# A change to a kernel

A Trainium2 kernel in raw Bass. Each change is traced through the code before it is run; then its result is given, and at the end why.

## The inputs

From the reference program:

~~~python
kernel_name = 'mk_hybrid_d2_jaxref_r8_a70ec0'
~~~

The reference program's inputs, by name, type and shape:

~~~text
L0_attn_a_hidden_states: float32 [8, 256, 256]
L0_attn_a_Wq: float32 [256, 256]
L0_attn_a_Wk: float32 [256, 256]
L0_attn_a_Wv: float32 [256, 256]
L0_attn_a_Wo: float32 [256, 256]
L0_attn_b_Wq: float32 [256, 256]
L0_attn_b_bq: float32 [256]
L0_attn_b_Wk: float32 [256, 256]
L0_attn_b_bk: float32 [256]
L0_attn_b_Wv: float32 [256, 256]
L0_attn_b_bv: float32 [256]
L0_attn_b_Wo: float32 [256, 256]
L0_attn_b_bo: float32 [256]
L0_ffn_weight: float32 [256, 256]
L0_ffn_scale_weight: float32 [256]
L0_ffn_bias: float32 [256]
L1_attn_a_qkv_w: float32 [768, 256]
L1_attn_a_qkv_norm_w: float32 [256]
L1_attn_a_proj_w: float32 [256, 256]
L1_attn_a_proj_norm_w: float32 [256]
L1_attn_a_norm_w: float32 [256]
L1_attn_a_s: float32 [16]
L1_attn_b_Wq: float32 [256, 256]
L1_attn_b_Wk: float32 [256, 256]
L1_attn_b_Wv: float32 [256, 256]
L1_attn_b_Wo: float32 [256, 256]
L1_attn_b_bo: float32 [256]
L1_attn_b_lq1: float32 [8]
L1_attn_b_lq2: float32 [8]
L1_attn_b_lk1: float32 [8]
L1_attn_b_lk2: float32 [8]
L1_ffn_W1: float32 [1024, 256]
L1_ffn_W2: float32 [256, 1024]
L1_ffn_W3: float32 [1024, 256]
~~~

## The kernel

This version passes the check below. Parts that the changes do not touch are left out, as marked.

~~~python
from contextlib import ExitStack
import concourse.bass as bass
from concourse import mybir
F32 = mybir.dt.float32
F32R = mybir.dt.float32r
ALU = mybir.AluOpType
ACT = mybir.ActivationFunctionType
AX = mybir.AxisListType
P = 128
B = 8
S = 256
C = 256
CT = C // P
TT = S // P
HID = 1024
HT = HID // P
# ... lines 17 to 27 left out
    def __init__(self, name, kind, slots=0, rows=0, groups=0, depth=0, n_max=0, n_exp=0, n_out=0, scale=1.0):
        self.name, self.kind = name, kind
        self.slots, self.rows, self.groups, self.depth = slots, rows, groups, depth
        self.n_max, self.n_exp, self.n_out, self.scale = n_max, n_exp, n_out, scale
ATTN_A0 = dict(slots=2, rows=64, groups=8, depth=16, n_max=8, n_exp=8, n_out=4, scale=0.25)
RET1 = dict(slots=2, rows=64, groups=8, depth=16, n_max=0, n_exp=8, n_out=4)
ATTN_B0 = dict(n_max=2, n_exp=2, n_out=4, scale=0.5)
STAGES = [
    Stage("attn_a0", "narrow", **ATTN_A0),
    Stage("ffn0", "ffn0"),
    Stage("attn_b0", "wide", **ATTN_B0),
    Stage("ffn0", "ffn0"),
    Stage("ret1", "narrow", **RET1),
    Stage("ffn1", "ffn1"),
    Stage("attn_b1", "tokens", scale=8.0 ** -0.5),
    Stage("ffn1", "ffn1"),
]
def increments(st):
    n = dict(stats=TT, meanvar=TT, vareps=1, rstd=1, xn=TT, xT=1, xh=1, xl=1, y=1, xres=1)
    if st.name == "ret1":
        n.update(rstd_sq=1, ms2=1, ms2e=1, r2=1, rr=1, xh=CT)
    if st.name in ("ffn0", "attn_b0", "attn_b1"):
        n.update(xbias=1)
    if st.kind == "ffn1":
        n.update(y=0, up=HT // 2, silu=HT // 2, hid=HT // 2, hh=HT // 2, hl=HT // 2, down=HT // 2, xres=TT)
    if st.kind in ("narrow", "wide"):
        n.update(qp=1, kp=1, vp=1, qh=1, ql=1, kh=1, kl=1, vev=1)
        n.update(scoresT=st.n_exp, probs=st.n_exp, pv=st.n_exp, outT=st.n_out, out_tok=st.n_out,
                 normed=st.n_out, aT=1, ah=1, al=1)
        if st.n_max:
            n.update(scores=st.n_max, rowmax=st.n_max, maxT=1, maxh=1, maxl=1, recip=st.n_out)
    if st.kind == "wide":
        n.update(qh=4, ql=4, kh=CT, kl=CT, pv=4)
    if st.kind == "narrow":
        n.update(qstore=48, kstore=48, qload=16 * st.slots, kload=16 * st.slots)
        if st.n_max:
            n.update(maxrows=32 * st.slots, maxzero=st.slots)
    if st.kind == "tokens":
        n.update(qp=1, kp=1, vp=1, qev=1, kev=1, vev=1, halves=TT * 2 * len(PAIRS), prod=TT * PRODS, summed=TT * PRODS, clamped=TT, smax=TT, less=TT,
# ... lines 67 to 73 stand in the diff
    return n
class Signals:
    def __init__(self, ctx, nc):
        self.per = [increments(st) for st in STAGES]
        names = list(dict.fromkeys(k for n in self.per for k in n))
        self.sem = {k: ctx.enter_context(nc.semaphore(f"s_{k}")) for k in names}
# ... lines 80 to 85 left out
def build(nc, T, out):
    ctx = ExitStack()
    with ctx:
        def sb(name, shape, dt=F32):
            return ctx.enter_context(nc.sbuf_tensor(name, shape, dt))
        def sem(name):
            return ctx.enter_context(nc.semaphore(name))
        sig = Signals(ctx, nc)
        x = sb("x", [P, B, TT * C])
# ... lines 95 to 97 left out
        negs = sb("negs", [P, 16])
        half_pow = sb("half_pow", [P, 32])
        with nc.sbuf_tensor("below", [P, 1024], F32), nc.sbuf_tensor("w2_staged", [P, 2, HT, C], F32R) as w2_staged:
# ... lines 101 to 103 left out
        W = {}
        for n, cols in dict(a0_q=C, a0_k=C, a0_v=C, a0_o=C, f0=C, b0_q=C, b0_k=C, b0_v=C, b0_o=C, w1=HID, w3=HID).items():
# ... lines 106 to 108 left out
        w2_tile = sb("w2", [P, 2, HT, C], F32R)
        W["w2"] = (w2_tile[:, 0], w2_tile[:, 1])
# ... lines 111 to 119 left out
        qkvn, projn, nwb = sb("qkvn", [P, CT]), sb("projn", [P, CT]), sb("nwb", [P, C])
# ... lines 121 to 132 left out
        QT = (sb("QT_h", [P, CT, S], F32R), sb("QT_l", [P, CT, S], F32R))
        KT = (sb("KT_h", [P, CT, S], F32R), sb("KT_l", [P, CT, S], F32R))
# ... lines 135 to 137 left out
        Ks = sb("Ks", [P, 8, S], F32R)
        mx = sb("mx", [P, TT, 32])
        MT = (sb("MT_h", [P, S], F32R), sb("MT_l", [P, S], F32R))
        pr = [sb(f"pr{i}", [P, TT * 512]) for i in range(2)]
        OS = sb("OS", [P, S])
        qt, kt_, vt = (scratch[:, 2048 + n * 512:2560 + n * 512].rearrange("p (t c) -> p t c", t=TT) for n in range(3))
        prods = [pr[0][:], pr[1][:], scratch[:, 0:1024], scratch[:, 1024:2048]]
# ... lines 145 to 148 left out
        ON = sb("ON", [P, TT, C])
        ON2 = sb("ON2", [P, TT, C])
        sq = sb("sq", [P, TT, C])
        sel_raw = sq[:].rearrange("p t c -> p (t c)")
        swb = ON2[:, 0, :]
        ssq, ssqe, hr = sb("ssq", [P, 32]), sb("ssqe", [P, 32]), sb("hr", [P, 32])
        aT = (sb("aT_h", [P, CT, S], F32R), sb("aT_l", [P, CT, S], F32R))
        sg, hf = (q[:].rearrange("p t c -> p (t c)") for q in (ON, ON2))
        hid = [tuple(Qs[:, 512 * n:512 * n + 512].rearrange("p (a t) -> p a t", a=2) for n in (2 * k, 2 * k + 1))
               for k in range(2)]
        r2t, hr0 = sb("r2t", [P, TT]), sb("hr0", [P, 32])
        absw = tmpw.rearrange("p (j n) -> p j n", j=4)
        qd = nc.dram_tensor("q_stack", [2, 3, P, S], F32, kind="Internal").ap()
        kd = nc.dram_tensor("k_stack", [2, 3, P, S], F32, kind="Internal").ap()
        SC = [ctx.enter_context(nc.psum_tensor(f"SC{i}", [P, 1024], F32)) for i in range(2)]
        OT = [ctx.enter_context(nc.psum_tensor(f"OT{i}", [P, 512], F32)) for i in range(2)]
# ... lines 165 to 170 stand in the diff
        raw_first, raw_in = ([sem(f"{q}{n}") for n in range(3)] for q in ("raw_first", "raw_in"))
        w_split, w_step = sem("w_split"), sem("w_step")
        had_ps, w2_h_done, w2_l_done = sem("had_ps"), sem("w2_h_done"), sem("w2_l_done")
# ... lines 174 to 183 stand in the diff
            at, size = ((0, 512), (512, 512), (1024, 2048))[raw_part(n)]
# ... lines 185 to 191 stand in the diff
            if st.name == "ret1":
                return [quarter[n] for n in (2, 3, 2, 3)]
            if st.kind in ("narrow", "wide"):
                return quarter
            return [q[:] for q in ((pa, pb, pa, OT[0]) if st.kind == "tokens" else (OT[0],))]
        def sequences(eng, pieces, back, parts=(), between=None):
# ... lines 198 to 200 left out
            for n in range(len(cuts) - 1):
                with eng.Fori(cuts[n], cuts[n + 1]) as i:
# ... lines 203 to 206 left out
        def is_first(b):
            return isinstance(b, int) and b == 0
        def in_stage(eng, s, i):
            per, base = sig.per[s], sig.base[s]
            apart = eng.engine in (mybir.EngineType.Pool, mybir.EngineType.SP)
            def wait(name, k, alone=apart):
                eng.wait_ge(sig.sem[name], i * per[name] + (base[name] + k))
                if alone:
                    eng.sem_inc(passed, 1)
            def prev(name, alone=apart):
                if name in per:
                    eng.wait_ge(sig.sem[name], i * per[name] + base[name])
                    if alone:
                        eng.sem_inc(passed, 1)
            return wait, prev
        def stage_start(eng, s):
            if s:
                eng.wait_ge(sig.sem["xres"], sig.base[s]["xres"])
        def three(pe, out_ap, left, right, first, last):
            terms = [(a, b) for a in range(len(left)) for b in range(len(right)) if a + b < 2]
            for n, (a, b) in enumerate(terms):
# ... lines 228 to 235 left out
        def stack_q(st):
            return Qs[:, 0:st.groups * st.slots * S].rearrange("p (g s t) -> p g s t", g=st.groups, s=st.slots)
# ... lines 238 to 241 left out
        n_const = 16 * (3 + 4 + 6 + 4)
        block = ctx.enter_context(nc.Block())
        @block.sync
        def _(sp):
            for b in range(B):
# ... lines 247 to 254 stand in the diff
            for dst, src in ((caus[:], T["caus"]), (had_raw[:], T["had"]), (sel_raw, T["sel"])):
                sp.dma_start(dst, src).then_inc(const_in, 16)
            for dst, n in ((bq, "b0_bq"), (bk, "b0_bk"), (qkvn, "r1_qkvn"), (projn, "r1_projn")):
                sp.dma_start(dst[:], T[n]).then_inc(const_in, 16)
            for dst, n in ((bv[:], "b0_bv"), (bo0[:], "b0_bo"), (bo1[:], "b1_bo"), (bf[:], "f0_b"), (swb, "f0_s"), (nwb[:], "r1_nw")):
# ... lines 260 to 266 stand in the diff
            for s, st in enumerate(STAGES):
                if st.kind == "narrow":
                    stage_start(sp, s)
                    sp.wait_ge(stack_clear, cleared(s))
                    D, Qg = st.depth, stack_q(st)
                    def stores(b):
                        wait, prev = in_stage(sp, s, b)
                        for parts, dram, low, store, load in ((QT, qd, "ql", "qstore", "qload"), (KT, kd, "kl", "kstore", "kload")):
                            wait(low, 1)
                            prev(load)
                            for t in range(3):
                                part = (0, 0, 1)[t] if dram is qd else (0, 1, 0)[t]
                                sp.dma_start(dram[:, t, :, :].rearrange("h p t -> p h t"),
                                             parts[part][:].bitcast(F32)).then_inc(sig.sem[store], 16)
                    def loads(b):
                        wait, prev = in_stage(sp, s, b)
                        prev("scoresT")
                        for slot in range(st.slots):
                            r0 = st.rows * slot + 2
                            if slot == 0:
                                wait("qstore", 48)
                            sp.dma_start(Qg[r0:r0 + 3 * D, :, slot, :].bitcast(F32),
                                         qd[slot].rearrange("t (d j) n -> (t d) j n", j=P // D)).then_inc(sig.sem["qload"], 16)
                            if slot == 0:
                                wait("kstore", 48)
                            sp.dma_start(Ks[r0:r0 + 3 * D, :, :].bitcast(F32),
                                         kd[slot].rearrange("t (d j) n -> (t d) j n", j=P // D)).then_inc(sig.sem["kload"], 16)
                    def back(i, ahead):
                        wait, prev = in_stage(sp, s, i)
                        if st.n_max:
                            wait("maxl", 1)
                            wait("scores", st.n_max)
                            for slot in range(st.slots):
                                for part in range(2):
                                    r = st.rows * slot + part
                                    sp.dma_start(Qg[r:r + 1, :, slot, :].bitcast(F32),
                                                 MT[part][8 * slot:8 * slot + 8, :].bitcast(F32)).then_inc(sig.sem["maxrows"], 16)
                        ahead(0)
                        ahead(1)
                    sequences(sp, [stores, loads], back)
                if s == len(STAGES) - 1:
                    with sp.Fori(0, B) as i:
                        wait, prev = in_stage(sp, s, i)
                        wait("xres", sig.per[s]["xres"])
                        sp.dma_start(out[bass.ds(i, 1)].rearrange("a (t p) c -> p (a t) c", p=P),
                                     x[:, bass.ds(i, 1), :].rearrange("p a (t c) -> p (a t) c", t=TT)).then_inc(sig.sem["stored"], 16)
                    sp.wait_ge(sig.sem["stored"], sig.total["stored"])
        @block.gpsimd
        def _(pool):
            steps = 0
            def step(ins):
                nonlocal steps
                steps += 1
# ... lines 320 to 327 stand in the diff
            def prepare(names):
                for n in names:
                    v = raw_view(n)
                    same = [m for m in ORDER if raw_part(m) == raw_part(n)]
                    if n == same[0]:
                        pool.wait_ge(raw_first[raw_part(n)], 16)
                    else:
                        pool.wait_ge(raw_in[raw_part(n)], 16 * same.index(n))
                    h = W[n][0]
                    low = len(W[n]) > 1 and W[n][1]
                    if n == "f0":
                        pool.wait_ge(const_in, n_const)
                        for t in range(CT):
                            step(pool.tensor_tensor(v[:, t, :], v[:, t, :], swb, ALU.mult))
                    if n.startswith("r1"):
                        a = qscale[:, 3:4] if n == "r1_o" else qscale[:, 2:3]
                        pool.wait_ge(q_scales, 2)
                        step(pool.tensor_scalar(v, v, a, 1.0, ALU.mult, ALU.min))
                        step(pool.tensor_scalar(v, v, -1.0, ROUND_MAGIC, ALU.max, ALU.add))
                        step(pool.tensor_scalar(v, v, -ROUND_MAGIC, None, ALU.add))
                    if n == "w2":
                        src, dst = v, tmpw.rearrange("p (t n) -> p t n", t=HT)
                        for stride in (1, 2, 4):
                            sv = src.rearrange("p (a two b) n -> p a two (b n)", two=2, b=stride)
                            dv = dst.rearrange("p (a two b) n -> p a two (b n)", two=2, b=stride)
                            step(pool.tensor_tensor(dv[:, :, 0, :], sv[:, :, 0, :], sv[:, :, 1, :], ALU.add))
                            step(pool.tensor_tensor(dv[:, :, 1, :], sv[:, :, 0, :], sv[:, :, 1, :], ALU.subtract))
                            src, dst = dst, src
                        v = src
                        h, low = w2_raw
                        step(pool.tensor_scalar(v, v, float(HID) ** -0.5, None, ALU.mult))
                    step(pool.tensor_copy(h[:], v))
                    if low:
                        step(pool.tensor_tensor(low[:], v, h[:].bitcast(F32), ALU.subtract))
                    pool.sem_inc(w_split, 1)
                    if n != same[-1]:
                        load_raw(pool, same[same.index(n) + 1], raw_in)
            def cut_mask():
                for h in range(16):
                    pool.wait_ge(mask_exp, h + 1)
                    step(pool.tensor_tensor(mask[:, h, :], mask[:, h, :], caus[:], ALU.mult))
                pool.sem_inc(mask_done, 1)
            def clear_wide():
# ... lines 371 to 384 stand in the diff
                def rstd_of(b):
                    wait, prev = in_stage(pool, s, b)
                    wait("meanvar", TT)
                    pool.tensor_scalar(ve[:], mv[:, :, 1], LN_EPS, None, ALU.add).then_inc(sig.sem["vareps"], 1)
                    wait("vareps", 1)
                    pool.tensor_tensor(rstd[:], ve[:], half_pow[:, 0:TT], ALU.pow).then_inc(sig.sem["rstd"], 1)
                    if st.name == "ret1":
                        wait("ms2", 1)
                        pool.tensor_scalar(ms2e[:], ms2[:], F32_EPS, None, ALU.add).then_inc(sig.sem["ms2e"], 1)
                        wait("ms2e", 1)
                        pool.tensor_tensor(r2[:], ms2e[:], half_pow[:, 0:TT], ALU.pow).then_inc(sig.sem["r2"], 1)
                    if st.name in rowbias:
                        wait("xn", TT)
                        xv = x[:, bass.ds(b, 1), :].rearrange("p a (t c) -> p (a t) c", t=TT)
                        bb = rowbias[st.name][:].rearrange("p (a c) -> p a c", a=1).to_broadcast([P, TT, C])
                        pool.tensor_tensor(xv, xv, bb, ALU.add).then_inc(sig.sem["xbias"], 1)
                    if st.kind == "narrow" and st.n_max:
                        prev("scoresT")
                        Qg = stack_q(st)
                        for slot in range(st.slots):
                            r = st.rows * slot
                            pool.memset(Qg[r:r + 2, :, slot, :].bitcast(F32), 0.0).then_inc(sig.sem["maxzero"], 1)
                            wait("maxzero", slot + 1)
                def back(i, ahead):
                    wait, prev = in_stage(pool, s, i)
                    ahead(0)
                    if st.name == "attn_b1":
                        wait("outT", TT)
                        prev("aT")
                        flat, clipped = (q[:].rearrange("p t c -> p (t c)") for q in (ON, ON2))
                        pool.tensor_scalar(clipped, flat, SQRT_MAX, -SQRT_MAX, ALU.min, ALU.max).then_inc(sig.sem["clip"], 1)
                        wait("ssq", 1)
                        pool.tensor_scalar(ssqe[:], ssq[:], 1e-5, None, ALU.add).then_inc(sig.sem["ssqe"], 1)
                        wait("ssqe", 1)
                        pool.tensor_tensor(hr0[:], ssqe[:], half_pow[:], ALU.pow).then_inc(sig.sem["hpow"], 1)
                        wait("hpow", 1)
                        pool.tensor_scalar(ssqe[:], ssq[:], F32_MAX / 16, 1.0 - LAM_INIT, ALU.is_lt, ALU.mult).then_inc(sig.sem["inrange"], 1)
                        wait("inrange", 1)
                        pool.tensor_tensor(hr[:], hr0[:], ssqe[:], ALU.mult).then_inc(sig.sem["hr"], 1)
                        wait("hr", 1)
                        wait("sq", 1)
                        heads = [q[:].rearrange("p t (h d) -> p (t h) d", d=16) for q in (ON, ON2)]
# ... lines 427 to 437 stand in the diff
            rows = 65 if st.kind == "wide" else P
            wait("pv", o + 1 if st.kind == "wide" else 2 * o + 2)
            if o:
                wait("out_tok", o)
            else:
                prev("out_tok")
            act.activation(OS[0:rows, :], OT[o % 2][0:rows, 0:S], ACT.Copy).then_inc(sig.sem["outT"], 1)
        @block.scalar
        def _(act):
# ... lines 447 to 452 stand in the diff
            for s, st in enumerate(STAGES):
                stage_start(act, s)
                if s == 1:
                    act.wait_ge(dve_setup, 2)
                    act.activation(lamp[:, :, 2:3], lamp[:, :, 0:1], ACT.Exp).then_inc(act_setup, 1)
                if st.kind == "ffn1" and s == 5:
                    for t in range(0, HT, 2):
                        act.wait_ge(had_ps, t // 2 + 1)
                        act.activation(W["w2"][0][:, t:t + 2, :].rearrange("p a n -> p (a n)"), OT[t // 2 % 2][:], ACT.Copy)\
# ... lines 462 to 465 left out
                ret = st.name == "ret1"
                def x_high(b):
                    wait, prev = in_stage(act, s, b)
                    wait("xT", 1)
                    prev({"ffn0": "y", "ffn1": "up"}.get(st.kind, "vp"))
                    if ret:
                        for t in range(CT):
                            act.activation(xT[0][:, t, :], fp[0][:, t * S:(t + 1) * S], ACT.Copy, scale=qkvn[:, t:t + 1])\
                               .then_inc(sig.sem["xh"], 1)
                    else:
                        act.activation(xT[0][:].rearrange("p a n -> p (a n)"), fp[0], ACT.Copy).then_inc(sig.sem["xh"], 1)
                def qk_high(b):
                    wait, prev = in_stage(act, s, b)
                    if st.kind == "tokens":
                        for dst, p, ps, done in ((qt, "qp", fp[1], "qev"), (kt_, "kp", fp[2], "kev")):
                            wait(p, 1)
                            if not (is_first(b)):
                                wait("prod", made("scores", 1) - TT * PRODS)
                            act.activation(dst.rearrange("p t c -> p (t c)"), ps, ACT.Copy).then_inc(sig.sem[done], 1)
# ... lines 485 to 504 left out
                def v_out(b):
                    wait, prev = in_stage(act, s, b)
                    if st.kind == "tokens":
                        wait("vp", 1)
                        prev("prod")
                        act.activation(vt.rearrange("p t c -> p (t c)"), fp[3], ACT.Copy).then_inc(sig.sem["vev"], 1)
# ... lines 511 to 520 left out
                def back(i, ahead):
# ... lines 522 to 524 left out
                    if st.kind == "ffn1":
                        for r in range(HT // 2):
# ... lines 527 to 539 left out
                            act.activation(hid[r % 2][0][:].rearrange("p a n -> p (a n)"), hf[:], ACT.Copy).then_inc(sig.sem["hh"], 1)
                    if st.kind == "tokens":
                        prev("hn")
                        token_probs(wait, 1)
                        for t in range(TT):
# ... lines 545 to 548 left out
                            act.activation(ON[:, t, :], OT[t][:, 0:C], ACT.Copy).then_inc(sig.sem["outT"], 1)
                        wait("clip", 1)
                        act.activation(sq[:].rearrange("p t c -> p (t c)"), ON2[:].rearrange("p t c -> p (t c)"), ACT.Square,
                                       scale=1.0 / 4).then_inc(sig.sem["sq"], 1)
                        ahead(3)
                    if st.kind in ("narrow", "wide"):
                        if st.n_max:
# ... lines 556 to 558 left out
                            act.activation(MT[0][0:nh, :], pa[0:nh, 0:S], ACT.Copy, scale=-1.0).then_inc(sig.sem["maxh"], 1)
# ... lines 560 to 562 left out
                        for r in range(st.n_exp):
                            if st.n_max:
# ... lines 565 to 569 left out
                                act.activation(pr[r % 2][:], SC[r % 2][:], ACT.Exp, scale=st.scale).then_inc(sig.sem["probs"], 1)
# ... lines 571 to 585 left out
                    if st.kind in ("narrow", "wide", "tokens"):
                        wait("aT", 1)
                        prev("y")
                        if ret:
                            for t in range(CT):
                                act.activation(aT[0][:, t, :], pa[:, t * S:(t + 1) * S], ACT.Copy, scale=projn[:, t:t + 1])\
                                   .then_inc(sig.sem["ah"], 1)
                        else:
                            act.activation(aT[0][:].rearrange("p a n -> p (a n)"), pa[:], ACT.Copy).then_inc(sig.sem["ah"], 1)
                    if st.kind == "tokens":
                        ahead(2)
# ... lines 597 to 612 stand in the diff
                ret = st.name == "ret1"
                if s == 1:
                    dve.wait_ge(const_in, n_const)
                    dve.tensor_copy(had[:], had_raw[:]).then_inc(had_done, 1)
                    dve.tensor_copy(sel[:].rearrange("a b c -> a (b c)"), sel_raw).then_inc(had_done, 1)
                    dve.wait_ge(had_done, 2)
                    lprod = sq[:, 0, 0:16].rearrange("p (a b) -> p a b", a=2)
                    dve.tensor_tensor(lprod, lamv[:, 0:4:2, :], lamv[:, 1:4:2, :], ALU.mult).then_inc(dve_setup, 1)
                    dve.wait_ge(dve_setup, 1)
                    dve.tensor_reduce(lamp[:, :, 0:1], lprod, AX.X, ALU.add).then_inc(dve_setup, 1)
                    dve.wait_ge(abs_in, 64)
                    for j, n in enumerate(("q", "k", "v", "o")):
                        dve.tensor_reduce(absum[:, j:j + 1], absw[:, j, :], AX.X, ALU.add, apply_absolute_value=True).then_inc(abs_rows, 1)
                    dve.wait_ge(act_setup, 1)
                    dve.tensor_tensor(lamt[:, 0:1], lamp[:, 1, 2:3], lamp[:, 0, 2:3], ALU.subtract).then_inc(dve_setup, 1)
                    dve.wait_ge(dve_setup, 3)
                    dve.tensor_scalar(lamt[:, 1:2], lamt[:, 0:1], -LAM_INIT, None, ALU.add).then_inc(dve_setup, 1)
                    dve.wait_ge(abs_ps, 1)
                    dve.tensor_reduce(qscale[:, 0:1], pb[:, 0:3], AX.X, ALU.add).then_inc(abs_sum, 1)
                    dve.tensor_copy(qscale[:, 1:2], pb[:, 3:4]).then_inc(abs_sum, 1)
                    dve.wait_ge(abs_sum, 2)
                    dve.tensor_scalar(qscale[:, 0:1], qscale[:, 0:1], 1.0 / (3 * C * C), 1e-5, ALU.mult, ALU.max).then_inc(abs_sum, 1)
                    dve.tensor_scalar(qscale[:, 1:2], qscale[:, 1:2], 1.0 / (C * C), 1e-5, ALU.mult, ALU.max).then_inc(abs_sum, 1)
                    dve.wait_ge(abs_sum, 4)
                    dve.reciprocal(qscale[:, 2:4], qscale[:, 0:2]).then_inc(q_scales, 2)
                if ret:
                    dve.wait_ge(mask_done, 1)
                if st.name == "ffn1" and s == 5:
                    for t in range(0, HT, 2):
                        dve.wait_ge(w2_h_done, t // 2 + 1)
# ... lines 643 to 648 stand in the diff
                        dve.wait_ge(x0_in, 16) if is_first(b) else dve.wait_ge(x_in, 16 * (B - 1))
                    for t in range(TT):
                        dve.bn_stats(bst[:, t, :], x[:, bass.ds(b, 1), t * C:(t + 1) * C]).then_inc(sig.sem["stats"], 1)
# ... lines 652 to 657 stand in the diff
                        wait("rstd", 1)
                        dve.tensor_tensor(r2t[:], rstd[:], rstd[:], ALU.mult).then_inc(sig.sem["rstd_sq"], 1)
                        wait("rstd_sq", 1)
                        dve.tensor_tensor(ms2[:], r2t[:], mv[:, :, 1], ALU.mult).then_inc(sig.sem["ms2"], 1)
                def normalise(b):
# ... lines 663 to 665 left out
                    if ret:
                        wait("r2", 1)
                        dve.tensor_tensor(rr[:], r2[:], rstd[:], ALU.mult).then_inc(sig.sem["rr"], 1)
# ... lines 669 to 671 left out
                    for t in range(TT):
                        dve.tensor_scalar(xn[:, t, :], x[:, bass.ds(b, 1), t * C:(t + 1) * C], mv[:, t, 0:1], scale_of[:, t:t + 1],
                                          ALU.subtract, ALU.mult).then_inc(sig.sem["xn"], 1)
                def x_low(b):
                    wait, prev = in_stage(dve, s, b)
                    wait("xh", sig.per[s]["xh"])
                    if ret:
                        for t in range(CT):
                            ins = dve.scalar_tensor_tensor(out=xT[1][:, t, :], in0=fp[0][:, t * S:(t + 1) * S], scalar=qkvn[:, t:t + 1],
                                                           in1=xT[0][:, t, :].bitcast(F32), op0=ALU.mult, op1=ALU.subtract)
                        ins.then_inc(sig.sem["xl"], 1)
                    else:
                        dve.tensor_tensor(xT[1][:].rearrange("p a n -> p (a n)"), fp[0], xT[0][:].bitcast(F32).rearrange("p a n -> p (a n)"),
                                          ALU.subtract).then_inc(sig.sem["xl"], 1)
                def qk_low(b):
# ... lines 687 to 689 left out
                    for parts, ps, h, l, bias in ((QT, fp[1], "qh", "ql", bq), (KT, fp[2], "kh", "kl", bk)):
                        wait(h, sig.per[s][h])
                        if st.kind == "wide" and parts is QT:
                            for n in range(4):
                                t, r0 = n // 2, 64 * (n % 2)
                                dve.scalar_tensor_tensor(out=QM[1][r0:r0 + 64, n, :], in0=ps[r0:r0 + 64, t * S:(t + 1) * S],
                                                         scalar=bias[r0:r0 + 64, t:t + 1], in1=QM[0][r0:r0 + 64, n, :].bitcast(F32),
                                                         op0=ALU.add, op1=ALU.subtract).then_inc(sig.sem[l], 1)
# ... lines 698 to 702 left out
                        else:
                            flat = [q[:].rearrange("p a n -> p (a n)") for q in parts]
                            a = qscale[:, 0:1] if ret else 1.0
                            dve.scalar_tensor_tensor(out=flat[1], in0=ps, scalar=a, in1=flat[0].bitcast(F32),
                                                     op0=ALU.mult, op1=ALU.subtract).then_inc(sig.sem[l], 1)
                def v_wide(b):
                    wait, prev = in_stage(dve, s, b)
                    if st.kind == "wide":
                        wait("vp", 1)
                        prev("pv")
                        for t in range(TT):
                            ins = dve.tensor_tensor(Vw[:, t, :, 0:64], fp[3][:, t * C:(t + 1) * C].rearrange("p (h d) -> p h d", h=4),
# ... lines 715 to 724 left out
                def score_products(b, t):
# ... lines 726 to 732 left out
                    for u in range(SCORE_SUMS):
                        dst = buffer(b, "scores", t, u)
                        if d in PAIRS:
                            product_of(dst, d).then_inc(sig.sem["halves"], 1)
# ... lines 737 to 741 left out
                            dve.tensor_tensor(dst, dst, sc1, ALU.add).then_inc(sig.sem["prod"], 1)
                            d += 2
                        else:
                            product_of(dst, d).then_inc(sig.sem["prod"], 1)
                            d += 1
                def value_products(b, t):
                    vv = vt[:, t, :].rearrange("p (h d) -> p h d", h=16)
                    for u in range(4):
                        dst = buffer(b, "values", t, u)
                        dve.tensor_tensor(dst.rearrange("p (h a d) -> p h a d", h=4, a=HD),
                                          d3[:, :, 4 * u:4 * u + 4].rearrange("p a (h o) -> p h a o", o=1).to_broadcast([P, 4, HD, 16]),
                                          vv[:, 4 * u:4 * u + 4, :].rearrange("p h (o d) -> p h o d", o=1).to_broadcast([P, 4, HD, 16]),
                                          ALU.mult).then_inc(sig.sem["prod"], 1)
                def token_softmax(b, t, between):
# ... lines 756 to 765 left out
                    dve.tensor_tensor(s3, s3, m1[:].rearrange("p (q a) -> p q a", a=1).to_broadcast([P, HALVES, HALVES]),
                                      ALU.subtract).then_inc(sig.sem["less"], 1)
                    wait("probs", t + 1)
                    dve.tensor_reduce(r1[:], s3, AX.X, ALU.add).then_inc(sig.sem["psum"], 1)
# ... lines 770 to 773 left out
                    dve.tensor_scalar(lr1[:], m1[:, HD:HALVES], lamt[:, 1:2], None, ALU.mult).then_inc(sig.sem["lamrec"], 1)
# ... lines 775 to 779 left out
                    dve.tensor_tensor(d3, s3[:, 0:HD, 0:HD], m1[:, 0:HD].rearrange("p (q a) -> p q a", a=1).to_broadcast([P, HD, HD]),
                                      ALU.mult).then_inc(sig.sem["part1"], 1)
                    dve.tensor_tensor(e3, s3[:, HD:HALVES, HD:HALVES], lr1[:].rearrange("p (q a) -> p q a", a=1).to_broadcast([P, HD, HD]),
                                      ALU.mult).then_inc(sig.sem["part2"], 1)
                    wait("part2", t + 1)
                    dve.tensor_tensor(dif, dif, dif2, ALU.add).then_inc(sig.sem["normed"], 1)
# ... lines 786 to 793 left out
                def masked(b, r):
# ... lines 795 to 803 left out
                    dve.tensor_tensor(pv_[:, 1, :, P:S], sv[:, 1, :, P:S], heads[:, :, 0:P], ALU.mult).then_inc(sig.sem["probs"], 1)
# ... lines 805 to 818 left out
                def heads_out(wait, prev, o):
# ... lines 820 to 842 left out
                    for t in range(TT):
                        ins = dve.tensor_tensor(ON[:, t, 64 * o:64 * o + 64].rearrange("p (h d) -> p h d", h=4), pv_[:, t, :, 0:16],
                                                rec[:, t, :].rearrange("p (h d) -> p h d", d=1).to_broadcast([P, 4, 16]), ALU.mult)
                    ins.then_inc(sig.sem["normed"], 1)
                def back(i, ahead):
# ... lines 848 to 851 left out
                    if st.kind == "ffn1":
                        for r in range(HT // 2):
# ... lines 854 to 858 left out
                            dve.tensor_tensor(hf[:], SC[r % 2][:, 512:1024], sg[:], ALU.mult).then_inc(sig.sem["hid"], 1)
# ... lines 860 to 862 left out
                            dve.tensor_tensor(hid[r % 2][1][:].rearrange("p a n -> p (a n)"), hf[:],
                                              hid[r % 2][0][:].bitcast(F32).rearrange("p a n -> p (a n)"), ALU.subtract).then_inc(sig.sem["hl"], 1)
# ... lines 865 to 868 left out
                    if st.kind in ("narrow", "wide"):
# ... lines 870 to 877 left out
                        if st.n_max:
                            nh = 2 * st.n_max
                            wait("maxh", 1)
                            dve.scalar_tensor_tensor(out=MT[1][0:nh, :], in0=pa[0:nh, 0:S], scalar=-1.0, in1=MT[0][0:nh, :].bitcast(F32),
                                                     op0=ALU.mult, op1=ALU.subtract).then_inc(sig.sem["maxl"], 1)
# ... lines 883 to 885 left out
                        if st.name == "attn_a0":
# ... lines 887 to 899 left out
                                ahead(4)
                                for r in (5, 6, 7):
                                    masked(i, r)
                            if st.kind == "wide" and o == 2:
                                ahead(4)
                            heads_out(wait, prev, o)
# ... lines 906 to 925 stand in the diff
                        value_products(i, 0)
                        ahead(2)
                        token_softmax(i, 1, lambda: ahead(3))
                        value_products(i, 1)
                        ahead(5)
                        wait("sq", 1)
                        dve.tensor_reduce(ssq[:], sq[:].rearrange("p t (h d) -> p (t h) d", d=16), AX.X, ALU.add).then_inc(sig.sem["ssq"], 1)
                        ahead(6)
                        ahead(7)
                    if st.kind in ("narrow", "wide", "tokens"):
                        wait("ah", sig.per[s]["ah"])
                        if ret:
                            for t in range(CT):
                                ins = dve.scalar_tensor_tensor(out=aT[1][:, t, :], in0=pa[:, t * S:(t + 1) * S], scalar=projn[:, t:t + 1],
                                                               in1=aT[0][:, t, :].bitcast(F32), op0=ALU.mult, op1=ALU.subtract)
                            ins.then_inc(sig.sem["al"], 1)
                        else:
                            dve.tensor_tensor(aT[1][:].rearrange("p a n -> p (a n)"), pa[:], aT[0][:].bitcast(F32).rearrange("p a n -> p (a n)"),
                                              ALU.subtract).then_inc(sig.sem["al"], 1)
# ... lines 945 to 948 left out
                    if st.kind == "ffn1":
                        wait("down", HT // 2)
                        for t, ps in enumerate((pa, pb)):
                            xt = x[:, bass.ds(i, 1), t * C:(t + 1) * C]
                            dve.tensor_tensor(xt, xt, ps[:, 0:C].rearrange("p (a c) -> p a c", a=1), ALU.add).then_inc(sig.sem["xres"], 1)
                    else:
                        wait("y", 1)
                        xt, yv = x[:, bass.ds(i, 1), :], pb[:].rearrange("p (a c) -> p a c", a=1)
                        if ret:
                            ins = dve.scalar_tensor_tensor(out=xt, in0=yv, scalar=qscale[:, 1:2], in1=xt, op0=ALU.mult, op1=ALU.add)
                        else:
                            ins = dve.tensor_tensor(xt, xt, yv, ALU.add)
# ... lines 961 to 970 left out
        def _(pe):
            pe.wait_ge(primed, 1)
            pe.wait_ge(first_in, 48)
            pe.wait_ge(ones_done, 3 + ATTN_A0["slots"])
            for s, st in enumerate(STAGES):
# ... lines 976 to 1035 left out
                def sums(b, kind, t):
                    wait, prev = in_stage(pe, s, b)
                    terms, width, ps = (SCORE_SUMS, 512, SC[t]) if kind == "scores" else (4, C, OT[t])
                    for n in range(terms):
                        m = made(kind, t) - terms + n
                        wait("prod", m + 1)
                        for c in range(0, 1024, width):
                            dst = ps[:, c:c + width] if kind == "scores" else ps[:, 0:C]
# ... lines 1044 to 1047 left out
                def scores(b, r):
# ... lines 1049 to 1052 left out
                    for u in range(4):
                        n = 4 * k + u
                        dst = SC[r % 2][:, u * S:(u + 1) * S]
# ... lines 1056 to 1060 left out
                def scores_t(b, r):
# ... lines 1062 to 1064 left out
                    for kt in range(TT):
                        dst = SC[r % 2][:, kt * 512:(kt + 1) * 512]
# ... lines 1067 to 1076 left out
                def early(b):
# ... lines 1078 to 1082 left out
                    if st.kind == "narrow":
                        wait("qload", 16 * st.slots)
                        wait("kload", 16 * st.slots)
                        if st.n_max:
                            wait("maxzero", st.slots)
                    for r in range(EARLY):
                        (scores_t if st.name == "ret1" else scores)(b, r)
                def back(i, ahead):
# ... lines 1091 to 1136 left out
                    if st.kind in ("narrow", "wide"):
                        for r in range(EARLY, st.n_max):
                            scores(i, r)
                        if st.n_max:
# ... lines 1141 to 1146 left out
                            if st.kind == "narrow":
# ... lines 1148 to 1150 left out
                                wait("maxrows", 32 * st.slots)
# ... lines 1152 to 1176 left out
                        def to_tokens(o):
# ... lines 1178 to 1180 left out
                            rows = 65 if st.kind == "wide" else P
# ... lines 1182 to 1272 left out
def kernel(**inputs):
# ... lines 1274 to 1277 left out
    arrays, T = {}, {}
    for name, a in _layouts(inputs).items():
        arrays[f"in_{name}"] = a
        T[name] = nc.dram_tensor(f"in_{name}", a.shape, mybir.dt.from_np(a.dtype), kind="ExternalInput").ap()
# ... lines 1282 to 1285 left out
~~~

## The check

Each version is built for the chip and then run in the instruction-level simulator with its race detector on. The run must end, and the outputs must be finite and agree with the reference within bounds. A version can fail by a data race, a semaphore race, a deadlock, NaN or inf, wrong values, a read of memory that it has not written, or a refusal by the build. The simulator fills memory that was never written with NaN and refuses most reads of bytes that still belong to an earlier tile.

## Change 1, to the kernel above

~~~diff
--- before.py
+++ after.py
@@ -67,7 +67,7 @@
                  probs=TT, psum=TT, recip=TT, lamrec=TT, part1=TT, part2=TT, normed=TT, outT=TT,
                  clip=1, sq=1, ssq=1, ssqe=1, hpow=1, inrange=1, hr=1, hn=1, aT=1, ah=1, al=1)
     if st.name == "ret1":
-        n.update(n1=1, n2=1, sq1=1, sq2=1, e1=1, e2=1, rn1=1, rn2=1, nw=1)
+        n.update(weighted=1, sums=2, e1=1, rn1=1, rn1_sq=1, ms_w=1, e2=1, rn2=1, rn12=1, n2=1)
         n.update(ah=CT)
     if st is STAGES[-1]:
         n.update(stored=16)
@@ -165,6 +165,7 @@
         pa = ctx.enter_context(nc.psum_tensor("pa", [P, 512], F32))
         pb = ctx.enter_context(nc.psum_tensor("pb", [P, 512], F32))
         x0_in, x_in, first_in, const_in = sem("x0_in"), sem("x_in"), sem("first_in"), sem("const_in")
+        a0_in, a0_high, a0_low = sem("a0_in"), sem("a0_high"), sem("a0_low")
         negs_done, ones_done, zeroed, had_done = sem("negs_done"), sem("ones_done"), sem("zeroed"), sem("had_done")
         primed = sem("primed")
         passed = sem("passed")
@@ -174,10 +175,10 @@
         dve_setup, act_setup, abs_ps, q_scales = sem("dve_setup"), sem("act_setup"), sem("abs_ps"), sem("q_scales")
         abs_in, abs_rows, abs_sum = sem("abs_in"), sem("abs_rows"), sem("abs_sum")
         mask_exp, mask_done, stack_clear = sem("mask_exp"), sem("mask_done"), sem("stack_clear")
-        ORDER = ["a0_q", "a0_k", "a0_v", "a0_o", "f0", "b0_q", "b0_k", "b0_v", "b0_o", "w1", "w3", "r1_q", "r1_k", "r1_v", "r1_o",
+        ORDER = ["f0", "b0_q", "b0_k", "b0_v", "b0_o", "w1", "w3", "r1_q", "r1_k", "r1_v", "r1_o",
                  "b1_q", "b1_k", "b1_v", "b1_o", "w2"]
         LARGE = ("w1", "w3", "w2")
-        NEEDS = {"attn_a0": "a0_o", "ffn0": "f0", "attn_b0": "b0_o", "ret1": "r1_o", "ffn1": "w2", "attn_b1": "b1_o"}
+        NEEDS = {"ffn0": "f0", "attn_b0": "b0_o", "ret1": "r1_o", "ffn1": "w2", "attn_b1": "b1_o"}
         def raw_part(n):
             return 2 if n in LARGE else [m for m in ORDER if m not in LARGE].index(n) % 2
         def raw_view(n):
@@ -185,7 +186,12 @@
             return scratch[:, at:at + size].rearrange("p (t n) -> p t n", t=HT if n == "w2" else CT)
         def load_raw(eng, n, arrived):
             eng.dma_start(raw_view(n), T[n].rearrange("(t p) n -> p t n", p=P)).then_inc(arrived[raw_part(n)], 16)
+        A0 = ("a0_q", "a0_k", "a0_v", "a0_o")
+        a0_raw = {n: pr[k // 2][:, k % 2 * 512:k % 2 * 512 + 512].rearrange("p (t n) -> p t n", t=CT) for k, n in enumerate(A0)}
         def split_done(eng, name):
+            if name == "attn_a0":
+                eng.wait_ge(a0_low, len(A0))
+                return
             eng.wait_ge(w_split, ORDER.index(NEEDS[name]) + 1)
         quarter = [SC[n // 2][:, n % 2 * 512:n % 2 * 512 + 512] for n in range(4)]
         def front_psum(st):
@@ -247,8 +253,8 @@
                 sp.dma_start(x[:, b, :].rearrange("p (t c) -> p t c", t=TT),
                              T["hidden"][b].rearrange("(t p) c -> p t c", p=P)).then_inc(x_in if b else x0_in, 16)
                 if b == 0:
-                    load_raw(sp, "a0_q", raw_first)
-                    load_raw(sp, "a0_k", raw_first)
+                    for n in A0:
+                        sp.dma_start(a0_raw[n], T[n].rearrange("(t p) n -> p t n", p=P)).then_inc(a0_in, 16)
                     for dst, src in ((ident[:], T["ident"]), (negs[:], T["r1_s"].rearrange("(a n) -> a n", a=1).to_broadcast([P, 16])),
                                      (diff[:], T["diff"])):
                         sp.dma_start(dst, src).then_inc(first_in, 16)
@@ -260,7 +266,8 @@
                 sp.dma_start(dst, T[n].rearrange("(a n) -> a n", a=1).to_broadcast([P, C])).then_inc(const_in, 16)
             for j, n in enumerate(("lq1", "lk1", "lq2", "lk2")):
                 sp.dma_start(lamv[:, j, :], T[n].rearrange("(a n) -> a n", a=1).to_broadcast([P, 8])).then_inc(const_in, 16)
-            load_raw(sp, "w1", raw_first)
+            for n in ("f0", "b0_q", "w1"):
+                load_raw(sp, n, raw_first)
             for j, n in enumerate(("r1_q", "r1_k", "r1_v", "r1_o")):
                 sp.dma_start(absw[:, j, :].rearrange("p (t n) -> p t n", t=CT), T[n].rearrange("(t p) n -> p t n", p=P)).then_inc(abs_in, 16)
             sp.wait_ge(primed, 1)
@@ -320,8 +327,6 @@
                 ins.then_inc(w_step, 1)
                 pool.wait_ge(w_step, steps)
             step(pool.memset(half_pow[:], -0.5))
-            pool.wait_ge(first_in, 48)
-            pool.tensor_scalar(negs[:], negs[:], -1.0, None, ALU.mult).then_inc(negs_done, 1)
             def clear_stack():
                 step(pool.memset(Qs[:].bitcast(F32), 0.0))
                 pool.sem_inc(stack_clear, 1)
@@ -371,14 +376,20 @@
                 for q in (QM[0], QM[1], MT[0][:], MT[1][:]):
                     step(pool.memset(q.bitcast(F32), 0.0))
                 pool.sem_inc(stack_clear, 1)
-            jobs = {0: [lambda: prepare(ORDER[4:7]), lambda: prepare(ORDER[7:9]), cut_mask, lambda: prepare(ORDER[9:10]),
-                        lambda: prepare(ORDER[10:11])],
+            jobs = {0: [lambda: prepare(ORDER[0:3]), lambda: prepare(ORDER[3:5]), cut_mask, lambda: prepare(ORDER[5:6]),
+                        lambda: prepare(ORDER[6:7])],
                     1: [clear_wide],
-                    2: [lambda: prepare(ORDER[11:14]), lambda: prepare(ORDER[14:16]), lambda: prepare(ORDER[16:19]),
-                        lambda: prepare(ORDER[19:])],
+                    2: [lambda: prepare(ORDER[7:10]), lambda: prepare(ORDER[10:12]), lambda: prepare(ORDER[12:15]),
+                        lambda: prepare(ORDER[15:])],
                     3: [clear_stack]}
             clear_stack()
-            prepare(ORDER[:4])
+            step(pool.memset(Ks[:].bitcast(F32), 0.0))
+            for slot in range(ATTN_A0["slots"]):
+                r = ATTN_A0["rows"] * slot
+                step(pool.memset(Ks[r:r + 2, :, :].bitcast(F32), 1.0))
+                pool.sem_inc(ones_done, 1)
+            pool.wait_ge(first_in, 48)
+            pool.tensor_scalar(negs[:], negs[:], -1.0, None, ALU.mult).then_inc(negs_done, 1)
             pool.wait_ge(primed, 1)
             for s, st in enumerate(STAGES):
                 stage_start(pool, s)
@@ -427,11 +438,19 @@
                         pool.tensor_tensor(heads[1], heads[0], hr[:].rearrange("p (h d) -> p h d", d=1).to_broadcast([P, 32, 16]),
                                            ALU.mult).then_inc(sig.sem["hn"], 1)
                     if st.name == "ret1":
-                        for q, e, r, eps in (("sq1", "e1", "rn1", 1e-6), ("sq2", "e2", "rn2", F32_EPS)):
-                            wait(q, 1)
-                            pool.tensor_scalar(ssqe[:, 0:TT], ssq[:, 0:TT], 1.0 / C, eps, ALU.mult, ALU.add).then_inc(sig.sem[e], 1)
-                            wait(e, 1)
-                            pool.tensor_tensor(hr[:, 0:TT], ssqe[:, 0:TT], half_pow[:, 0:TT], ALU.pow).then_inc(sig.sem[r], 1)
+                        def chain(name, *args, scalar=True):
+                            (pool.tensor_scalar if scalar else pool.tensor_tensor)(*args).then_inc(sig.sem[name], 1)
+                            wait(name, 1)
+                        rn1, rn2, e1, rsq = (hr[:, n * TT:(n + 1) * TT] for n in range(4))
+                        wait("sums", 2)
+                        chain("e1", e1, ssq[:, 0:TT], 1.0 / C, 1e-6, ALU.mult, ALU.add)
+                        chain("rn1", rn1, e1, half_pow[:, 0:TT], ALU.pow, scalar=False)
+                        chain("rn1_sq", rsq, rn1, rn1, ALU.mult, scalar=False)
+                        chain("ms_w", rsq, rsq, ssq[:, TT:2 * TT], ALU.mult, scalar=False)
+                        chain("e2", rsq, rsq, 1.0 / C, F32_EPS, ALU.mult, ALU.add)
+                        chain("rn2", rn2, rsq, half_pow[:, 0:TT], ALU.pow, scalar=False)
+                        prev("n2")
+                        chain("rn12", hr0[:, 0:TT], rn1, rn2, ALU.mult, scalar=False)
                 todo = jobs.get(s, [])
                 sequences(pool, [rstd_of], back, range(1, len(todo) + 1), lambda n: todo[n]())
         def evac_out(act, st, wait, prev, o):
@@ -447,6 +466,9 @@
             for signal in sig.sem.values():
                 act.sem_inc(signal, 1)
             act.sem_inc(primed, 1)
+            act.wait_ge(a0_in, 16 * len(A0))
+            for n in A0:
+                act.activation(W[n][0][:], a0_raw[n], ACT.Copy).then_inc(a0_high, 1)
             act.wait_ge(negs_done, 1)
             for h in range(16):
                 act.activation(mask[:, h, :], diff[:], ACT.Exp, scale=negs[:, h:h + 1]).then_inc(mask_exp, 1)
@@ -597,16 +619,12 @@
                 sequences(act, [x_high, qk_high, v_out] + ([first_probs] if st.kind == "tokens" else []), back)
         @block.vector
         def _(dve):
-            dve.wait_ge(primed, 1)
             dve.memset(ones[:], 1.0).then_inc(ones_done, 1)
-            dve.memset(Ks[:].bitcast(F32), 0.0).then_inc(zeroed, 1)
             dve.memset(V[:], 0.0).then_inc(zeroed, 1)
             dve.memset(Vw[:, :, :, 64:65], 1.0).then_inc(ones_done, 1)
-            dve.wait_ge(zeroed, 2)
+            dve.wait_ge(zeroed, 1)
             dve.memset(V[:, :, :, 16:17], 1.0).then_inc(ones_done, 1)
-            for slot in range(ATTN_A0["slots"]):
-                r = ATTN_A0["rows"] * slot
-                dve.memset(Ks[r:r + 2, :, :].bitcast(F32), 1.0).then_inc(ones_done, 1)
+            dve.wait_ge(primed, 1)
             for s, st in enumerate(STAGES):
                 stage_start(dve, s)
                 fp = front_psum(st)
@@ -643,6 +661,10 @@
                         dve.tensor_tensor(W["w2"][1][:, t:t + 2, :].rearrange("p a n -> p (a n)"), OT[t // 2 % 2][:],
                                           W["w2"][0][:, t:t + 2, :].rearrange("p a n -> p (a n)").bitcast(F32), ALU.subtract)\
                            .then_inc(w2_l_done, 1)
+                def low_a0():
+                    for k, n in enumerate(A0):
+                        dve.wait_ge(a0_high, k + 1)
+                        dve.tensor_tensor(W[n][1][:], a0_raw[n], W[n][0][:].bitcast(F32), ALU.subtract).then_inc(a0_low, 1)
                 def stats(b):
                     wait, prev = in_stage(dve, s, b)
                     if s == 0:
@@ -652,6 +674,8 @@
                     wait("stats", TT, alone=True)
                     for t in range(TT):
                         dve.bn_aggr(mv[:, t, :], bst[:, t, :]).then_inc(sig.sem["meanvar"], 1)
+                    if s == 0 and is_first(b):
+                        low_a0()
                 def mean_square(b):
                     wait, prev = in_stage(dve, s, b)
                     if ret:
@@ -906,20 +930,22 @@
                         ahead(5)
                         if ret:
                             wait("normed", st.n_out)
-                            for src, dst, q, r, n in ((ON, ON2, "sq1", "rn1", "n1"), (ON2, ON, "sq2", "rn2", "n2")):
+                            for t in range(TT):
+                                ins = dve.tensor_tensor(ON2[:, t, :], ON[:, t, :], nwb[:], ALU.mult)
+                            ins.then_inc(sig.sem["weighted"], 1)
+                            wait("weighted", 1)
+                            for n, src in enumerate((ON, ON2)):
+                                if n:
+                                    wait("sums", 1)
                                 for t in range(TT):
+                                    at = n * TT + t
                                     ins = dve.tensor_tensor_reduce(out=sq[:, t, :], in0=src[:, t, :], in1=src[:, t, :], scale=1.0, scalar=0.0,
-                                                                   op0=ALU.mult, op1=ALU.add, accum_out=ssq[:, t:t + 1])
-                                ins.then_inc(sig.sem[q], 1)
-                                wait(r, 1)
-                                for t in range(TT):
-                                    if q == "sq1":
-                                        ins = dve.scalar_tensor_tensor(out=dst[:, t, :], in0=src[:, t, :], scalar=hr[:, t:t + 1], in1=nwb[:],
-                                                                       op0=ALU.mult, op1=ALU.mult)
-                                    else:
-                                        ins = dve.tensor_scalar(dst[:, t, :], src[:, t, :], hr[:, t:t + 1], None, ALU.mult)
-                                ins.then_inc(sig.sem[n], 1)
-                                wait(n, 1)
+                                                                   op0=ALU.mult, op1=ALU.add, accum_out=ssq[:, at:at + 1])
+                                ins.then_inc(sig.sem["sums"], 1)
+                            wait("rn12", 1)
+                            for t in range(TT):
+                                ins = dve.tensor_scalar(ON[:, t, :], ON2[:, t, :], hr0[:, t:t + 1], None, ALU.mult)
+                            ins.then_inc(sig.sem["n2"], 1)
                     if st.kind == "tokens":
                         ahead(0)
                         wait("vev", 1)
~~~

### Trace

1. Hunks in order.
   - `increments`: ret1 drops n1, sq1, sq2, nw and gains weighted, sums=2, rn1_sq, ms_w, rn12.
   - New semaphores a0_in, a0_high, a0_low.
   - `ORDER` and `NEEDS` lose the a0 names; `a0_raw` views lie in pr[0] and pr[1]; `split_done` gets an attn_a0 branch.
   - SP loads four a0 weights into pr, and later f0, b0_q, w1 into scratch.
   - Pool: the negs step moves, job slices are renumbered, the Ks fill arrives from DVE.
   - Pool ret1 back: a chain over ssq, hr, hr0.
   - ACT: four high copies. DVE: setup memsets before `primed`, and `low_a0` in `stats`.
   - DVE ret1 back: weighted product, two sums, one final scale.

2. Renumbering. The new `ORDER` has 16 names: f0 0, b0 1-4, w1 5, w3 6, r1 7-10, b1 11-14, w2 15. Jobs [0:3], [3:5], [5:6], [6:7] name the same weights as old [4:7], [7:9], [9:10], [10:11]. Stage 2 slices [7:10], [10:12], [12:15], [15:] match the old ones shifted by 4. Four small names left the front, so parity holds: f0 part 0, b0_q part 1, w1 part 2. `prepare` waits `raw_first` 16 for each of these, and SP loads exactly those three. Then b0_k has index 1 in part 0 and waits raw_in 16, which the load issued after f0 supplies. `w_split` for ffn0 becomes 1 and for attn_b0 becomes 5, matching its increments.

3. Are the a0 weights read before they arrive? SP issues four DMAs, each adding 16. ACT runs `act.wait_ge(a0_in, 16 * len(A0))`, the full 64, so no partial count is trusted. The views are pr[0] 0:512, pr[0] 512:1024, pr[1] 0:512, pr[1] 512:1024; each is [P, 2, 256], the shape of the weight copy. ACT writes W high and increments a0_high to 1..4. DVE waits k+1, subtracts into W low, and raises a0_low to 4. All operands are SBUF, legal on both engines.

4. Can Exp overwrite pr while `low_a0` reads it? The new branch waits `a0_low` 4. Its PE call is in left-out lines, but the branch exists for that name and the call site is unedited. Score matmuls follow the projections using those weights, and ACT Exp follows score signals. So pr is rewritten only downstream of all four DVE reads.

5. Could `low_a0` deadlock or run more than once? `is_first(b)` requires a Python integer 0, so loop variables do not match. DVE reaches it after `bn_aggr`. ACT needs only SP's loads for the four copies; its later negs_done wait needs Pool, which waits on first_in from SP. Pool reaches that after its own memsets. No edge returns to DVE, so there is no cycle.

6. Ks moved engines. Pool zeros Ks through `step`, waiting w_step, then writes ones at rows 0:2 and 64:66 and increments ones_done after each. DVE contributes 3: ones, Vw, V column. The sum 5 equals PE's `3 + ATTN_A0["slots"]`, and reaching 5 needs every increment, so no subset can satisfy it. The V column waits zeroed 1, now the V memset alone.
   Does SP's load of Ks race with Pool, given that stack_clear is raised before the Ks memset? `stores` waits `kl`; DVE makes kl from a projection, and PE projects only after ones_done 5. Therefore the load is after both Pool writes.

7. Early DVE memsets precede `primed`, but touch ones_done and zeroed only, not primed signals. `dve.wait_ge(primed, 1)` still stands before the stages. Pool's negs step is also outside sig. ACT waits negs_done 1 before reading negs.

8. ret1 DVE side. After normed 4, two products write ON2, the last increments weighted, and DVE waits. Pass n=0 writes ssq columns 0 and 1 from ON; `wait("sums", 1)` guards the reuse of sq; pass n=1 writes columns 2 and 3 from ON2. Waits in iteration i are 2i+base+1 and 2i+base+2, matching two increments. Incrementing only the last of two tiles relies on VectorE's queue, which the Trainium skill calls strict FIFO. The final product overwrites ON after rn12, which is downstream of sums 2, so both reads of ON are done.

9. ret1 Pool side. hr slices are rn1 0:2, rn2 2:4, e1 4:6, rsq 6:8, inside 32. Every `chain` waits its own signal before the next instruction, covering the Pool read-after-write warning in the Trainium skill's GPSIMD page. All ten names have counts equal to their increments.
   hr0 is shared with DVE: could iteration i+1 overwrite it while DVE reads? `prev("n2")` waits i completed n2 signals, so the earlier readers are finished; at i=0 it equals the base and passes, at i=7 it asks for seven. ssq is rewritten only after DVE has waited rn12, downstream of Pool's reads. ON2 is rewritten only after the next iteration's normed work, which lies after y and its n2-dependent transpose.

10. Arithmetic. Old: n1 = ON·rn1·nw, n2 = n1·rn2 with rn2 from mean n1². New: mean n1² = rn1²·sum((ON·nw)²)/C; rn12 = rn1·rn2 scales ON·nw. Algebra agrees, with 1e-6 and F32_EPS in the same places. The final tile remains ON under n2, as before.

11. Could the ret1 chain close a cycle? Pool runs `ahead(0)` before waiting sums; DVE runs `ahead(5)` before producing them. The next sequence's stats precede Pool's need, and rn12 depends only on sums and the previous n2. Semaphore growth is four, far from a concern by the printed names.

12. The riskiest new access is the reuse of pr after the weight staging, closed by `eng.wait_ge(a0_low, len(A0))` ahead of the projections; next is Ks, closed by ones_done 5. Left-out lines that might still name nw or zeroed leave a small residue. The forecast is a pass.

Verdict before the run: it passes the check (chance of passing: 85 in 100).

### Result

The version passed the check.

## Why change 1 passed

A near version failed with a data race:

~~~text
RaceCondition: Single-core race (core 0)
WRITE(sq) without proper synchronization with prior op WRITE(sq) which is DVE instruction #716, but this WRITE is only synchronized with DVE instructions through #715.
Prior Instruction I-2651 : DVE TENSOR_TENSOR_REDUCE wait:S[s_weighted]>=R[DVE_tmp_2648] out=[dt.float32@sq_set:[[512, 128], [1, 256]], dt.float32@ssq_set:[[32, 128], [1, 1]]] in=[dt.float32@ON_set:[[512, 128], [1, 256]], dt.float32@ON_set:[[512, 128], [1, 256]], 0, 1] isa_opcode=174 verify=True op_name=TENSOR_TENSOR_REDUCE rd1_en=True subdim=0 shape=CustomDveShape.TTSS imm2=0.0 row=1 perf_max=0 stateful=False 
[cut]
~~~

From that version to this one:

~~~diff
--- before.py
+++ after.py
@@ -68,5 +68,5 @@
                  clip=1, sq=1, ssq=1, ssqe=1, hpow=1, inrange=1, hr=1, hn=1, aT=1, ah=1, al=1)
     if st.name == "ret1":
-        n.update(weighted=1, sums=1, e1=1, rn1=1, rn1_sq=1, ms_w=1, e2=1, rn2=1, rn12=1, n2=1)
+        n.update(weighted=1, sums=2, e1=1, rn1=1, rn1_sq=1, ms_w=1, e2=1, rn2=1, rn12=1, n2=1)
         n.update(ah=CT)
     if st is STAGES[-1]:
@@ -443,5 +443,5 @@
                             wait(name, 1)
                         rn1, rn2, e1, rsq = (hr[:, n * TT:(n + 1) * TT] for n in range(4))
-                        wait("sums", 1)
+                        wait("sums", 2)
                         chain("e1", e1, ssq[:, 0:TT], 1.0 / C, 1e-6, ALU.mult, ALU.add)
                         chain("rn1", rn1, e1, half_pow[:, 0:TT], ALU.pow, scalar=False)
@@ -936,9 +936,11 @@
                             wait("weighted", 1)
                             for n, src in enumerate((ON, ON2)):
+                                if n:
+                                    wait("sums", 1)
                                 for t in range(TT):
                                     at = n * TT + t
                                     ins = dve.tensor_tensor_reduce(out=sq[:, t, :], in0=src[:, t, :], in1=src[:, t, :], scale=1.0, scalar=0.0,
                                                                    op0=ALU.mult, op1=ALU.add, accum_out=ssq[:, at:at + 1])
-                            ins.then_inc(sig.sem["sums"], 1)
+                                ins.then_inc(sig.sem["sums"], 1)
                             wait("rn12", 1)
                             for t in range(TT):
~~~

The place most easily broken is the scratch tile `sq` in the new ret1 sums. Pass `n = 0` writes `sq[:, t, :]` from `ON`, and pass `n = 1` writes the same two slices from `ON2`, on the same engine. What keeps it right is `if n: wait("sums", 1)`, together with `ins.then_inc(sig.sem["sums"], 1)` placed inside the `n` loop, `sums=2` in `increments`, and Pool's `wait("sums", 2)`.

The near version incremented `sums` once, after both passes, and had no wait between them. Its message names a prior TENSOR_TENSOR_REDUCE writing `sq`, reading `ON` twice and waiting on `s_weighted`: a write of the first pass. The later write of `sq` is synchronized only through #715, while the prior one is #716. The later instruction is not printed; it is likely the second pass's write to the same slice.

The deciding rule comes from the message: the race detector does not take DVE queue order as ordering two writes of the same bytes. In the passing version the wait covers the first pass, since its last reduce carries the increment. The kernel before the change was protected by `wait(r, 1)` and `wait(n, 1)` between its two passes.

On a chip. No chip run of this version is shown, and a pass in the simulator leaves that open.

The trace in hindsight. Step 8 decided it: `wait("sums", 1)` "guards the reuse of sq", with two increments matching targets of 1 and 2, which is exactly the guard that the near version lacked. Step 8 also rests a single increment for two tiles on strict FIFO; the pass accepts that increment, though the near run shows FIFO alone does not order two writes to the same bytes. Steps 4, 6 and 9 rest partly on left-out lines: the call of `split_done`, the PE projections, the copy that makes `kh`, the transpose that follows `n2`. The pass settles, for the simulator, the doubts about reusing `pr`, the `Ks` fill on Pool, the leftover names `nw` and `zeroed`, and a cycle in the ret1 chain.

To carry over. When two passes of a loop share a scratch output on VectorE, check that a completion wait or an explicit drain stands between them; the detector does not accept VectorE queue order for two writes of the same bytes.
